# A change to a kernel

A Trainium2 kernel in raw Bass. Each change is traced through the code before it is run; then its result is given, and at the end why.

## The inputs

From the reference program:

~~~python
kernel_name = 'mk_early_fusion_d1_tok_img768_r4_e365ab'
~~~

The reference program's inputs, by name, type and shape:

~~~text
x: float32 [64, 3, 224, 224]
txt: float32 [64, 77, 192]
L0_tok_stem_w: float32 [96, 3, 4, 4]
L0_tok_stem_b: float32 [96]
L0_tok_bn1_g: float32 [96]
L0_tok_bn1_b: float32 [96]
L0_tok_bn1_m: float32 [96]
L0_tok_bn1_v: float32 [96]
L0_tok_off_w: float32 [32, 96, 4, 4]
L0_tok_off_b: float32 [32]
L0_tok_dcn_w: float32 [192, 96, 4, 4]
L0_tok_dcn_b: float32 [192]
L0_tok_bn2_g: float32 [192]
L0_tok_bn2_b: float32 [192]
L0_tok_bn2_m: float32 [192]
L0_tok_bn2_v: float32 [192]
L0_attn_u: float32 [4, 1024, 192]
L0_attn_in_proj_w: float32 [4, 192, 768]
L0_attn_conv_w: float32 [4, 384, 4]
L0_attn_conv_b: float32 [4, 384]
L0_attn_x_proj_w: float32 [4, 384, 44]
L0_attn_dt_proj_w: float32 [4, 12, 384]
L0_attn_dt_proj_b: float32 [4, 384]
L0_attn_A_log: float32 [4, 384, 16]
L0_attn_D: float32 [4, 384]
L0_attn_out_proj_w: float32 [4, 384, 192]
L0_attn_head_w1: float32 [192, 192]
L0_attn_head_b1: float32 [192]
L0_attn_head_w2: float32 [192, 192]
L0_attn_head_b2: float32 [192]
L0_ffn_w1: float32 [768, 192]
L0_ffn_b1: float32 [768]
L0_ffn_w2: float32 [192, 768]
L0_ffn_b2: float32 [192]
~~~

## The kernel

This version passes the check below. Parts that the changes do not touch are left out, as marked.

~~~python
from contextlib import ExitStack
import concourse.bass as bass
from concourse import mybir
ALU = mybir.AluOpType
ACT = mybir.ActivationFunctionType
F32 = mybir.dt.float32
BF16 = mybir.dt.bfloat16
I32 = mybir.dt.int32
U32 = mybir.dt.uint32
EPS = 1e-5
SLOPE = 0.01
D = 192
KLO, KHI = 128, 64
DI = 384
MT = DI // 128
NS = 16
RANK = 12
LAYERS = 4
TXT = 77
GRID = 14
NPOS = GRID * GRID
T = NPOS + TXT
TT = T // 3
CO = 96
HS = 56
TAPS = 16
PIT = HS + 3
NENT = PIT * PIT
QP = NPOS // 2
FH = 768
FM = FH // 128
XDR = 96 + RANK
NY = MT * T
def bcast(ap, parts):
    return ap.unsqueeze(0).to_broadcast([parts] + list(ap.shape))
def program(nc, w, out):
    NB = w["x"].shape[0]
    tab = nc.dram_tensor("tab", [2 * NENT, 4 * CO], F32, kind="Internal").ap()
    h0 = nc.dram_tensor("h0", [NB, T, D], F32, kind="Internal").ap()
    wcd = nc.dram_tensor("wcd", [LAYERS, 128, 6 * DI], F32, kind="Internal").ap()
    pad = nc.dram_tensor("pad", [LAYERS, 128, MT * NS + MT], F32, kind="Internal").ap()
    with ExitStack() as keep:
        sb = lambda n, s, d=F32: keep.enter_context(nc.sbuf_tensor(n, s, d))
# ... lines 44 to 52 left out
def setup(nc, w, c, tab, wcd, pad):
    with ExitStack() as ctx:
        sb = lambda n, s, d=F32: ctx.enter_context(nc.sbuf_tensor(n, s, d))
        sem = lambda n: ctx.enter_context(nc.semaphore(n))
# ... lines 57 to 73 left out
        tot = ctx.enter_context(nc.psum_tensor("tot", [128, 2], F32))
# ... lines 75 to 90 left out
        NZ = 2
# ... lines 92 to 116 left out
        def _(pool):
            nc.gpsimd.memset(zero[:, :], 0.0).then_inc(zeroed, 1)
            nc.gpsimd.memset(b1[:, :], 0.0).then_inc(zeroed, 1)
            nc.gpsimd.memset(m1[:, :], 0.0).then_inc(zeroed, 1)
            nc.gpsimd.memset(c["w1q"][:, :, :], 0.0).then_inc(zeroed, 1)
            nc.gpsimd.memset(c["ones"][:, :], 1.0).then_inc(zeroed, 1)
            nc.gpsimd.memset(onesq[:, :], 1.0).then_inc(zeroed, 1)
        @block.scalar
        def _(act):
            act.wait_ge(step, 2)
            nc.scalar.activation(v1[:, :], v1[:, :], ACT.Sqrt).then_inc(act_step, 1)
            nc.scalar.activation(v2[:, :], v2[:, :], ACT.Sqrt).then_inc(act_step, 1)
            nc.scalar.activation(ab[:, :], c["w1q"][:, :, :].rearrange("p a b -> p (a b)"), ACT.Abs,
                                 accum_out=asum[:, 0:1]).then_inc(act_step, 1)
            act.wait_ge(act_step, 3)
            nc.scalar.activation(ab[:, 0:FM * D], c["w2q"][:, :, :].rearrange("p a b -> p (a b)"), ACT.Abs,
                                 accum_out=asum[:, 1:2]).then_inc(act_step, 1)
            for l in range(LAYERS):
                act.wait_ge(lay_ld, 16 * 10 * (l + 1))
                nc.scalar.activation(pa[:, 0:MT * NS], pa[:, 0:MT * NS], ACT.Exp).then_inc(pa_exp, 1)
        @block.tensor
        def _(pe):
            pe.wait_ge(act_step, 4)
            pe.wait_ge(zeroed, 6)
            nc.tensor.matmul(tot[:, :], onesq[:, :], asum[:, :], start=True, stop=True).then_inc(summed, 1)
# ... lines 142 to 144 left out
            def then(ins):
                n[0] += 1
                ins.then_inc(step, 1)
                dve.wait_ge(step, n[0])
# ... lines 149 to 191 left out
def tokens(nc, w, c, tab, h0, NB):
    with ExitStack() as ctx:
        sb = lambda n, s, d=F32: ctx.enter_context(nc.sbuf_tensor(n, s, d))
        ps = lambda n, s: ctx.enter_context(nc.psum_tensor(n, s, F32))
        sem = lambda n: ctx.enter_context(nc.semaphore(n))
        HR = HS // 2
# ... lines 198 to 201 left out
        G = [sb(f"G{i}", [QP, TAPS, 4, CO]) for i in range(2)]
# ... lines 203 to 234 left out
        PIX = [(0, 5), (5, 5), (10, 4)]
        ROWS = [(0, 8), (8, 8), (16, 8), (24, 4)]
        NCH = len(PIX) + len(ROWS)
        NCV = 2 * NCH
        def walk(eng, head, tail):
            head(0, 0)
            head(1, 1)
            tail(0, 0)
            if NB > 2:
                with eng.Fori(0, (NB - 2) // 2) as i:
                    head(2 * i + 2, 0)
                    tail(2 * i + 1, 1)
                    head(2 * i + 3, 1)
                    tail(2 * i + 2, 0)
            tail(NB - 1, 1)
# ... lines 250 to 299 left out
        def _(pe):
# ... lines 301 to 329 left out
            def tail(b, j):
                for t in range(2):
# ... lines 332 to 343 left out
                    for k in range(TAPS):
                        K = 97 if k == 0 else 96
# ... lines 346 to 351 left out
            def head(b, j):
                n = 0
                for hf in range(2):
                    fills = [(112, ng * CO) for _, ng in PIX] + [(CO, nr * HS) for _, nr in ROWS]
                    for p, cols in fills:
                        act.wait_ge(cv_full, b * NCV + n + 1)
                        nc.scalar.activation(lk[0:p, n % 2, 0:cols], pc[0:p, n % 2, 0:cols], ACT.Copy,
                                             scale=SLOPE).then_inc(cv_leak, 1)
                        n += 1
# ... lines 361 to 376 left out
        def _(dve):
            def head(b, j):
# ... lines 379 to 398 left out
                def then(ins):
                    m[0] += 1
                    ins.then_inc(dstep, 1)
                    dve.wait_ge(dstep, b * 10 + m[0])
# ... lines 403 to 422 left out
                nc.vector.tensor_tensor(wt[j][:, :, 3], r2[:, :, 0], r2[:, :, 1],
                                        ALU.mult).then_inc(idx_done, 1)
            def tail(b, j):
                for t in range(2):
                    dve.wait_ge(g_done[t], (b + 1) * (16 * TAPS))
# ... lines 428 to 433 left out
                    nc.vector.tensor_tensor(g[:, :, 0:2, :], g[:, :, 0:2, :], g[:, :, 2:4, :],
                                            ALU.add).then_inc(ip_step, 1)
                    dve.wait_ge(ip_step, (2 * b + t) * 2 + 2)
                    nc.vector.tensor_tensor(g[:, :, 0, :], g[:, :, 0, :], g[:, :, 1, :],
                                            ALU.add).then_inc(ip_done, 1)
                for t in range(2):
                    dve.wait_ge(dc_leak, 2 * b + t + 1)
# ... lines 441 to 444 left out
NR = 8
AHEAD = 4
HCR = 8
PAIRS = 7
SUMS = PAIRS + 2
FILLS = 12
ONE = 1
def mixer(nc, w, c, h0, wcd, pad, out, NB):
    with ExitStack() as ctx:
        sb = lambda n, s, d=F32: ctx.enter_context(nc.sbuf_tensor(n, s, d))
        ps = lambda n, s: ctx.enter_context(nc.psum_tensor(n, s, F32))
        sem = lambda n: ctx.enter_context(nc.semaphore(n))
        two = lambda n, s, d=F32: [sb(f"{n}{i}", s, d) for i in range(2)]
        NP = NB // 2
        UNITS = 8 * NP
# ... lines 460 to 467 left out
        hw1, hw2 = sb("hw1", [128, 2, D]), sb("hw2", [128, 2, D])
        hb1, fb1 = sb("hb1", [128, 2]), sb("fb1", [128, FM])
        fb2 = sb("fb2", [1, D])
        HI, HT = two("HI", [TT, 3, D]), two("HT", [TT, 3, D])
        OT = sb("OT", [TT, 3, D])
        X0, X1 = two("X0", [128, 276]), two("X1", [128, 277])
        XC, Z, DT, U, YF = (two(n, [128, MT, T]) for n in ("XC", "Z", "DT", "U", "YF"))
        XD = two("XD", [128, T])
        SPL = two("SPL", [96, T], BF16)
        rem, unit = sb("rem", [96, T]), sb("unit", [96, T])
        AB = sb("AB", [128, MT, T])
        tiny, pause, pool_one = sb("tiny", [1, 2]), sb("pause", [1, 4]), sb("pool_one", [1, 1])
# ... lines 480 to 487 left out
        h1 = sb("h1", [128, 2, T])
# ... lines 489 to 493 left out
        pQ = ps("pQ", [128, 2, 512])
# ... lines 495 to 498 left out
        out_st = sem("out_st")
# ... lines 500 to 504 left out
        b_full, c_full, decay, bx_done, scan_done, hc_done, pair_done, y_done = (sem(n) for n in (
            "b_full", "c_full", "decay", "bx_done", "scan_done", "hc_done", "pair_done", "y_done"))
        yf_done, gated = sem("yf_done"), sem("gated")
        q_full, q_act, q_dve = sem("q_full"), sem("q_act"), sem("q_dve")
        f1_done, ot_done, hi_used = sem("f1_done"), sem("ot_done"), sem("hi_used")
# ... lines 510 to 516 left out
        FRONT_LD = 16 * 6
        LN_STEPS = 6
        TURNS = 4
        class Change:
            def __init__(self, pair, before, bank, head, incoming, tail, again):
                self.fills, self.act, self.dve, self.norms, self.nth = before
                self.head, self.incoming, self.tail = head, incoming, tail
                self.pair, self.bank, self.again = pair, bank, again
                self.seq = ""
                self.w1 = self.add("A" * FM, tail is not None)
                self.t1 = self.add("AA", incoming)
                self.h1 = self.add("AA", head is not None)
                self.hd = self.add("DDD", head is not None)
                self.t2 = self.add("AA", head is not None)
                self.w2 = self.add("DDD", tail is not None)
                self.norm2 = self.norms + (1 if incoming else 0)
                self.after = (self.fills + len(self.seq), self.act + self.seq.count("A"), self.dve + self.seq.count("D"),
                              self.norm2 + (0 if head is None else 1), self.nth + (0 if tail is None else 1))
            def add(self, fills, here):
                n = len(self.seq)
                self.seq += fills if here else ""
                return n
            def count(self, n, kind):
                return (self.act if kind == "A" else ONE + self.dve) + self.seq[:n + 1].count(kind)
        FILLS_PAIR, ACTS_PAIR, DVES_PAIR = 2 * (2 + 2 + 3 + 2 + FM + 3), 2 * (2 + 2 + 2 + FM), 2 * (3 + 3)
        def changes(p, incoming):
            before = (FILLS_PAIR * p + TURNS, ACTS_PAIR * p + TURNS, DVES_PAIR * p, 4 * p + 2, 2 * p)
            a = Change(p, before, 0, 0, incoming, None, incoming)
            b = Change(p, a.after, len(a.seq) % 2, 1, incoming, 0, incoming)
            return a, b, Change(p, b.after, (len(a.seq) + len(b.seq)) % 2, None, False, 1, incoming)
        def steps(eng, enter, step, leave):
            enter()
            step(0, 0, 0, 0, False, True, None)
            with eng.Fori(0, LAYERS - 1) as l:
# ... lines 551 to 564 left out
            leave(b, c_)
        XP_FILL = 5
        CONV_AT = {2: (0, 4), 3: (4, 7), 4: (7, 12), 5: (12, 15), 6: (15, 18)}
        LAST_SUMS = {0: 4, 2: 3, 4: 1, 7: 0}
        def pieces(i, late):
            if i <= 7 + late:
                return [i - late] if i > late else []
            return {8: [], 9: [8, 9], 10: [10]}.get(i, [i]) if late else [i]
        SUM_AT = {3: (0,), 5: (2,), 7: (4,), 9: (6,), 12: (8,), 13: (10,), 14: (14,), 15: (12, 15)}
        W2_AT = (9, 11, 13)
        def fbase(u):
            return FILLS * u + 8
        LAST_OUT = fbase(UNITS - 1) + 2
        block = ctx.enter_context(nc.Block())
        @block.sync
        def _(sp):
            sp.wait_ge(zeroed, 7)
            for n, (dst, src) in enumerate(consts):
                sp.dma_start(dst, src).then_inc(const_ld if n < len(consts) - 1 else out_st, 16)
            def load_front(l):
                for dst, src in ((wc[:, :, :].rearrange("p a b -> p (a b)"), wcd[l]),
                                 (wz[:, 0, :], w["in_z"][l, 0:KLO]), (wz[0:KHI, 1, :], w["in_z"][l, KLO:D]),
                                 (xpw[:, :, :], w["xp"][l]), (dtw[96:96 + RANK, :], w["dtw"][l]),
                                 (cdb[:, :], w["cdb"][l])):
                    sp.dma_start(dst, src).then_inc(front_ld, 16)
            def load_h(n, s):
                sp.dma_start(HI[s][:, :, :], h0[n].rearrange("(t q) d -> q t d", q=TT)).then_inc(hi_ld[s], 16)
            def layers(p, u):
                with sp.Fori(0, LAYERS - 1) as l:
                    sp.wait_ge(fr_used, ONE + fbase(8 * p + 2 * l + 1))
                    load_front(l + 1)
                    sp.wait_ge(yf_done, ONE + 8 * p + 2 * l + 1)
                    sp.dma_start(pa[0][:, :], pad[l + 1]).then_inc(pa_ld[0], 16)
                    sp.wait_ge(yf_done, ONE + 8 * p + 2 * l + 2)
                    sp.dma_start(pa[1][:, :], pad[l + 1]).then_inc(pa_ld[1], 16)
                    sp.wait_ge(fr_used, ONE + fbase(8 * p + 2 * l + 2) + 2)
                    sp.dma_start(ow[:, :, :], w["ow"][l + 1]).then_inc(ow_ld, 16)
# ... lines 602 to 607 left out
            if NP > 1:
                with sp.Fori(0, NP - 1) as p:
                    layers(p, 8 * p)
                    for s in range(2):
                        sp.wait_ge(hi_used, 2 * p + s + 1)
                        load_h(2 * p + 2 + s, s)
                    sp.wait_ge(fr_used, ONE + fbase(8 * p + 7))
# ... lines 615 to 621 left out
            layers(NP - 1, UNITS - 8)
            sp.wait_ge(out_st, 16 * (NB + 1))
        @block.gpsimd
        def _(pool):
# ... lines 626 to 628 left out
            nc.gpsimd.memset(dA[:, :, :, :], 0.0).then_inc(zeroed, 1)
            pool.wait_ge(zeroed, 5)
            nc.gpsimd.memset(h1[KHI:KHI + 1, 1, :], 1.0).then_inc(zeroed, 1)
            pool.wait_ge(zeroed, 6)
            nc.gpsimd.memset(unit[:, :], 1.0).then_inc(zeroed, 1)
            pool.wait_ge(zeroed, 7)
            nc.gpsimd.memset(pool_one[:, :], 0.0).then_inc(u_done, ONE)
            def pair(u, j):
                pool.wait_ge(hc_done, ONE + u * NS + 2 * j + 2)
                a, b = (2 * j) % HCR, (2 * j + 1) % HCR
                nc.gpsimd.tensor_tensor(hcr[:, a, :, :], hcr[:, a, :, :], hcr[:, b, :, :], ALU.add).then_inc(pair_done, 1)
                pool.wait_ge(pair_done, u * PAIRS + j + 1)
            def split(u, s):
                hi, x = SPL[s], XD[s]
                n = [0]
                def then(ins):
                    n[0] += 1
                    ins.then_inc(split_step, 1)
                    pool.wait_ge(split_step, u * 5 + n[0])
                pool.wait_ge(fr_used, ONE + (fbase(u - 1) + 2 if not isinstance(u, int) or u else 0) + XP_FILL + 1)
                then(nc.gpsimd.tensor_tensor(hi[:, :], x[0:96, :], unit[:, :], ALU.mult))
                then(nc.gpsimd.tensor_tensor(rem[:, :], x[0:96, :], hi[:, :], ALU.subtract))
                then(nc.gpsimd.tensor_tensor(hi[32:64, :], rem[32:64, :], unit[32:64, :], ALU.mult))
                then(nc.gpsimd.tensor_tensor(hi[64:96, :], rem[64:96, :], unit[64:96, :], ALU.mult))
                then(nc.gpsimd.tensor_tensor(rem[64:96, :], rem[64:96, :], hi[64:96, :], ALU.subtract))
                nc.gpsimd.tensor_tensor(hi[64:96, :], rem[64:96, :], unit[64:96, :], ALU.mult).then_inc(split_done, 1)
                pool.wait_ge(split_done, u + 1)
            def step_size(u, s):
                pool.wait_ge(dt_log, u + 1)
                nc.gpsimd.tensor_tensor(DT[s][:, :, :], DT[s][:, :, :], AB[:, :, :], ALU.add).then_inc(dt_done, 1)
                pool.wait_ge(dt_done, u + 1)
                nc.gpsimd.tensor_tensor(U[s][:, :, :], DT[s][:, :, :], XC[s][:, :, :], ALU.mult).then_inc(u_done, 1)
                pool.wait_ge(u_done, ONE + u + 1)
            def gate(v, s):
                pool.wait_ge(yf_done, ONE + v + 1)
                pool.wait_ge(silu_z, v + 1)
                nc.gpsimd.tensor_tensor(YF[s][:, :, :], YF[s][:, :, :], Z[s][:, :, :], ALU.mult).then_inc(gated, 1)
                pool.wait_ge(gated, v + 1)
            def enter():
                pool.wait_ge(u_done, ONE)
                split(0, 0)
                step_size(0, 0)
            def step(u, s, p, l, has_out, has_front, ch):
                if has_out:
                    gate(u - 1, 1 - s)
                for j in range(PAIRS):
                    if has_front and j == 5:
                        split(u + 1, 1 - s)
                    if has_front and j == 6:
                        step_size(u + 1, 1 - s)
                    pair(u, j)
            steps(pool, enter, step, lambda b, c_: gate(UNITS - 1, 1))
        @block.tensor
        def _(pe):
            pe.wait_ge(const_ld, 16 * (len(consts) - 1))
            pe.wait_ge(out_st, 16)
            pe.wait_ge(zeroed, 7)
            def fill_free(f, n):
                pe.wait_ge(fr_used, ONE + f + n - 1)
            def out_mm(v, f, s, n):
                if n == 0:
                    pe.wait_ge(gated, v + 1)
                fill_free(f, n)
                for k in range(MT):
                    mm = nc.tensor.matmul(pF[:, n, 0:T], ow[:, k, n * 128:(n + 1) * 128], YF[s][:, k, :],
                                          start=(k == 0), stop=(k == MT - 1))
                mm.then_inc(fr_full, 1)
            def conv_mm(f, s, k):
                m, j = k // 6, k % 6
                if j == 0 and (not isinstance(f, int) or f + m):
                    fill_free(f, m)
                rhs = X0[s][:, j:j + T] if j < 4 else X1[s][:, 3 - 2 * (j - 4):3 - 2 * (j - 4) + T]
                mm = nc.tensor.matmul(pF[:, m % 2, 0:T], wc[:, j, m * 128:(m + 1) * 128], rhs,
                                      start=(j == 0), stop=(j == 5))
                if j == 5:
                    mm.then_inc(fr_full, 1)
            def z_mm(f, s, m, n):
                fill_free(f, n)
                o = pF[:, n % 2, 0:T]
                nc.tensor.matmul(o, wz[:, 0, m * 128:(m + 1) * 128], X0[s][:, 3:3 + T], start=True, stop=False)
                nc.tensor.matmul(o, wz[0:KHI, 1, m * 128:(m + 1) * 128], X1[s][0:KHI, 3:3 + T],
                                 start=False, stop=True).then_inc(fr_full, 1)
            def xp_mm(u, f, s, n):
                pe.wait_ge(silu_x, u + 1)
                fill_free(f, n)
                for k in range(MT):
                    mm = nc.tensor.matmul(pF[0:XDR, n % 2, 0:T], xpw[:, k, :], XC[s][:, k, :],
                                          start=(k == 0), stop=(k == MT - 1))
                mm.then_inc(fr_full, 1)
            def dt_mm(f, s, m, n):
                pe.wait_ge(fr_used, ONE + f + XP_FILL + 1)
                fill_free(f, n)
                nc.tensor.matmul(pF[:, n % 2, 0:T], dtw[96:96 + RANK, m * 128:(m + 1) * 128],
                                 XD[s][96:96 + RANK, :], start=True, stop=True).then_inc(fr_full, 1)
            def front_mm(u, f, s, i):
                for k in range(*CONV_AT.get(i, (0, 0))):
# ... lines 725 to 738 left out
            def b_mm(u, s, i):
                pe.wait_ge(bx_done, ONE + u * NS + i)
                nc.tensor.matmul(pB[:, 0:T], sel[:, i, :], SPL[s][:, :], start=True, stop=True).then_inc(b_full, 1)
            def c_mm(u, s, i):
                pe.wait_ge(hc_done, ONE + u * NS + i)
                nc.tensor.matmul(pC[:, 0:T], sel[:, NS + i, :], SPL[s][:, :], start=True, stop=True).then_inc(c_full, 1)
            def y_mm(u, i):
                if i < 2 * PAIRS:
                    pe.wait_ge(pair_done, u * PAIRS + i // 2 + 1)
                else:
                    pe.wait_ge(hc_done, ONE + u * NS + i + 1)
                if i == 0:
                    pe.wait_ge(yf_done, ONE + u)
                y = hcr[:, i % HCR, :, :].rearrange("p m t -> p (m t)")
                nc.tensor.matmul(pY[:, 0:512], ident[:, :], y[:, 0:512], start=(i == 0), stop=(i == NS - 1))
                nc.tensor.matmul(pY[:, 512:NY], ident[:, :], y[:, 512:NY], start=(i == 0),
                                 stop=(i == NS - 1)).then_inc(y_done, 1)
            def q_free(ch, n):
                if n >= 2:
                    k = ch.seq[n - 2]
                    pe.wait_ge(q_act if k == "A" else q_dve, ch.count(n - 2, k))
                else:
                    pe.wait_ge(q_act, ch.act)
                    pe.wait_ge(q_dve, ONE + ch.dve)
            def transposes(bank):
                for h in range(2):
                    for t in range(3):
                        mm = nc.tensor.transpose(pQ[:, (bank + h) % 2, t * TT:(t + 1) * TT],
                                                 xn[:, t, h * 128:(h + 1) * 128], ident[0:TT, 0:TT])
                    mm.then_inc(q_full, 1)
            def ffn_hidden(ch, i):
                if i < FM // 2:
                    for m in range(2 * i, 2 * i + 2):
                        q_free(ch, ch.w1 + m)
                        o = pQ[:, (ch.w1 + m + ch.bank) % 2, 0:T]
                        nc.tensor.matmul(o, c["w1q"][:, 0, m * 128:(m + 1) * 128], xf[:, 0, :], start=True, stop=False)
                        nc.tensor.matmul(o, c["w1q"][0:KHI, 1, m * 128:(m + 1) * 128], xf[0:KHI, 1, :],
                                         start=False, stop=True).then_inc(q_full, 1)
            def change(ch, i, out_base):
                bank = lambda n: (n + ch.bank) % 2
                if ch.incoming and i == 2:
                    pe.wait_ge(xn_done, ch.norms + 1)
                    q_free(ch, ch.t1)
                    q_free(ch, ch.t1 + 1)
                    transposes(bank(ch.t1))
                if ch.head is not None and i == 3:
                    pe.wait_ge(fr_used, ONE + out_base + 2)
                    for m in range(2):
                        R, n = (KLO, KHI)[m], ch.h1 + m
                        q_free(ch, n)
                        o = pQ[0:R, bank(n), 0:T]
                        nc.tensor.matmul(o, hw1[:, 0, m * 128:m * 128 + R], xh[:, 0, :], start=True, stop=False)
                        nc.tensor.matmul(o, hw1[0:KHI, 1, m * 128:m * 128 + R], xh[0:KHI, 1, :],
                                         start=False, stop=True).then_inc(q_full, 1)
                if ch.head is not None and i == 4:
                    pe.wait_ge(q_act, ch.count(ch.h1 + 1, "A"))
                    for k in range(3):
                        n = ch.hd + k
                        q_free(ch, n)
                        o = pQ[0:TT, bank(n), 0:D]
                        nc.tensor.matmul(o, h1[:, 0, k * TT:(k + 1) * TT], hw2[:, 0, :], start=True, stop=False)
                        nc.tensor.matmul(o, h1[0:KHI + 1, 1, k * TT:(k + 1) * TT], hw2[0:KHI + 1, 1, :],
                                         start=False, stop=True).then_inc(q_full, 1)
                if ch.head is not None and i == 8:
                    pe.wait_ge(xn_done, ch.norm2 + 1)
                    q_free(ch, ch.t2)
                    q_free(ch, ch.t2 + 1)
                    transposes(bank(ch.t2))
                if ch.tail is not None and i in W2_AT:
                    k = W2_AT.index(i)
                    pe.wait_ge(f1_done, ch.nth + 1)
                    n = ch.w2 + k
                    q_free(ch, n)
                    o = pQ[0:TT, bank(n), 0:D]
                    for m in range(FM):
                        nc.tensor.matmul(o, f1[:, m, k * TT:(k + 1) * TT], c["w2q"][:, m, :], start=(m == 0), stop=False)
                    nc.tensor.matmul(o, c["ones"][:, 0:TT], fb2[:, :], start=False, stop=True).then_inc(q_full, 1)
            def step(u, s, p, l, has_out, has_front, ch):
                f, o = fbase(u), 1 - s
                for i in range(NS):
                    if i == NS - 2 and has_front:
                        pe.wait_ge(split_done, u + 2)
                    if i < NS - 1:
                        c_mm(u, s, i + 1)
                    elif has_front:
                        c_mm(u + 1, o, 0)
                    if i < NS - 2:
                        b_mm(u, s, i + 2)
                    elif has_front:
                        b_mm(u + 1, o, i - (NS - 2))
                    for k in SUM_AT.get(i, ()):
                        y_mm(u, k)
                    if ch is not None and ch.tail is not None:
                        ffn_hidden(ch, i)
                    if has_out and i < 2:
                        if i == 0:
                            pe.wait_ge(ow_ld, 16 * (4 * p + l + (0 if has_front else UNITS // 2)))
                        out_mm(u - 1, f, o, i)
                    if ch is not None:
                        change(ch, i, f)
                    late = 1 if ch is not None and ch.incoming else 0
                    if has_front:
                        if i == 2 + late:
                            pe.wait_ge(front_ld, FRONT_LD * (4 * p + l + 1))
                            if late:
                                pe.wait_ge(q_act, ch.count(ch.t1 + 1, "A"))
                            elif has_out:
                                pe.wait_ge(fr_used, ONE + f + 2)
                            else:
                                pe.wait_ge(q_act, 4)
                        for k in pieces(i, late):
                            front_mm(u + 1, f + 2, o, k)
# ... lines 851 to 864 left out
            def leave(b, c_):
                f = LAST_OUT
                for n in range(2):
                    out_mm(UNITS - 1, f, 1, n)
                for ch in (b, c_):
                    for i in range(NS):
                        ffn_hidden(ch, i)
                        change(ch, i, f)
            steps(pe, enter, step, leave)
        @block.scalar
        def _(act):
            act.wait_ge(const_ld, 16 * (len(consts) - 1))
            act.wait_ge(zeroed, 7)
            nc.scalar.activation(tiny[:, 1:2], c["ones"][:, 0:1], ACT.Copy).then_inc(fr_used, ONE)
            def evac_head(f):
                for m in range(2):
                    R = (KLO, KHI)[m]
                    act.wait_ge(fr_full, f + m + 1)
                    nc.scalar.activation(xh[0:R, m, :], pF[0:R, m, 0:T], ACT.Copy).then_inc(fr_used, 1)
            def evac_out(f, s):
                act.wait_ge(fr_full, f + 1)
                nc.scalar.activation(X0[s][:, 3:3 + T], pF[:, 0, 0:T], ACT.Copy).then_inc(fr_used, 1)
                act.wait_ge(fr_full, f + 2)
                nc.scalar.activation(X1[s][0:KHI, 3:3 + T], pF[0:KHI, 1, 0:T], ACT.Copy)
                nc.scalar.activation(X1[s][KHI:128, 4:4 + T], pF[KHI:128, 1, 0:T], ACT.Copy).then_inc(fr_used, 1)
            def decays(u, s, i, fresh=False):
                if not fresh:
                    act.wait_ge(scan_done, u * NS + i - (NR - 1))
                for m in range(MT):
                    a = nc.scalar.activation(dA[:, i % NR, m, 1:T], DT[s][:, m, 1:T], ACT.Exp,
                                             scale=pa[s][:, m * NS + i:m * NS + i + 1])
                a.then_inc(decay, 1)
            def z_evac(f, s, m, n):
                act.wait_ge(fr_full, f + n + 1)
                nc.scalar.activation(Z[s][:, m, :], pF[:, n % 2, 0:T], ACT.Copy).then_inc(fr_used, 1)
            def gate_silu(s, f):
                act.wait_ge(fr_used, ONE + f)
                nc.scalar.activation(Z[s][:, :, :], Z[s][:, :, :], ACT.Silu).then_inc(silu_z, 1)
            def log_exp_table():
                act.preload_act_table_set("natural_log_exp_and_others")
            def dt_evac(f, s, m, n):
                act.wait_ge(fr_full, f + n + 1)
                b = cdb[:, MT + m:MT + m + 1]
                nc.scalar.activation(AB[:, m, :], pF[:, n % 2, 0:T], ACT.Abs, bias=b)
                nc.scalar.activation(DT[s][:, m, :], pF[:, n % 2, 0:T], ACT.Relu, bias=b).then_inc(fr_used, 1)
# ... lines 910 to 937 left out
            def rstd(g):
                act.wait_ge(ln_var, g + 1)
                nc.scalar.activation(lg[:, :], var[:, :], ACT.Ln).then_inc(ln_log, 1)
                act.wait_ge(ln_log, g + 1)
                nc.scalar.activation(rs[:, :], lg[:, :], ACT.Exp, scale=-0.5).then_inc(ln_exp, 1)
            def take_x(fills, s, b):
                act.wait_ge(q_full, fills + 1)
                nc.scalar.activation(X0[s][:, 3:3 + T], pQ[:, b, 0:T], ACT.Copy).then_inc(q_act, 1)
                act.wait_ge(q_full, fills + 2)
                nc.scalar.activation(X1[s][0:KHI, 3:3 + T], pQ[0:KHI, 1 - b, 0:T], ACT.Copy)
                nc.scalar.activation(X1[s][KHI:128, 4:4 + T], pQ[KHI:128, 1 - b, 0:T], ACT.Copy).then_inc(q_act, 1)
            def change(ch, i):
                bank = lambda n: (n + ch.bank) % 2
                if ch.tail is not None and i < FM // 2:
                    for m in range(2 * i, 2 * i + 2):
                        n = ch.w1 + m
                        act.wait_ge(q_full, ch.fills + n + 1)
                        nc.scalar.activation(f1[:, m, :], pQ[:, bank(n), 0:T], ACT.Identity,
                                             bias=fb1[:, m:m + 1]).then_inc(q_act, 1)
                if ch.tail is not None and i == 4:
                    act.wait_ge(q_act, ch.count(ch.w1 + FM - 1, "A"))
                    nc.scalar.activation(f1[:, :, :], f1[:, :, :], ACT.Gelu).then_inc(f1_done, 1)
                    log_exp_table()
                if ch.incoming and i == 0:
                    rstd(ch.norms)
                if ch.incoming and i == 2:
                    take_x(ch.fills + ch.t1, ch.head, bank(ch.t1))
                if ch.head is not None:
                    if i == 3:
                        for m in range(2):
                            R, n = (KLO, KHI)[m], ch.h1 + m
                            act.wait_ge(q_full, ch.fills + n + 1)
                            nc.scalar.activation(h1[0:R, m, :], pQ[0:R, bank(n), 0:T], ACT.Relu,
                                                 bias=hb1[0:R, m:m + 1]).then_inc(q_act, 1)
                    if i == 6:
                        rstd(ch.norm2)
                    if i == 9:
                        for m in range(2):
                            R, n = (KLO, KHI)[m], ch.t2 + m
                            act.wait_ge(q_full, ch.fills + n + 1)
                            nc.scalar.activation(xf[0:R, m, :], pQ[0:R, bank(n), 0:T], ACT.Copy).then_inc(q_act, 1)
                if ch.tail is not None and i == NS - 1:
                    act.wait_ge(ot_done, ch.nth + 1)
                    act.dma_start(out[ch.nth].rearrange("(t q) d -> q t d", q=TT), OT[:, :, :]).then_inc(out_st, 16)
            def step(u, s, p, l, has_out, has_front, ch):
                f, o = fbase(u), 1 - s
                for i in range(NS):
                    if i < NS - AHEAD:
                        decays(u, s, i + AHEAD, fresh=isinstance(u, int) and u == 0 and i + AHEAD < NR)
                    elif has_front:
                        if i == NS - AHEAD:
                            act.wait_ge(pa_ld[o], 16 * (4 * p + l + 1))
                        else:
                            act.wait_ge(dt_done, u + 2)
                            for k in {13: (0,), 14: (1, 2), 15: (3,)}[i]:
                                decays(u + 1, o, k)
                    if i == 1 and has_out:
                        evac_out(f, o) if ch is None or ch.head is None else evac_head(f)
                    if ch is not None:
                        change(ch, i)
                    if has_front:
                        if i == 4:
                            act.wait_ge(front_ld, FRONT_LD * (4 * p + l + 1))
                        for k in pieces(i, 1 if ch is not None and ch.incoming else 0):
                            front(u + 1, f + 2, o, k, True)
                    elif i == 8:
                        gate_silu(s, f)
                        log_exp_table()
            def enter():
                log_exp_table()
                for s in range(2):
                    rstd(s)
                    take_x(2 * s, s, 0)
                act.wait_ge(front_ld, FRONT_LD)
                for i in range(NS):
                    front(0, 0, 0, i, False)
                act.wait_ge(dt_done, 1)
                act.wait_ge(pa_ld[0], 16)
                for i in range(AHEAD):
                    decays(0, 0, i, fresh=True)
            def leave(b, c_):
                evac_head(LAST_OUT)
                for ch in (b, c_):
                    for i in range(NS):
                        change(ch, i)
            steps(act, enter, step, leave)
        @block.vector
        def _(dve):
            dve.wait_ge(zeroed, 7)
            for n, q in enumerate((bx_done, hc_done, yf_done, q_dve)):
                nc.vector.memset(pause[:, n:n + 1], 0.0).then_inc(q, ONE)
            def then(ins, g, n):
                ins.then_inc(ln_step, 1)
                dve.wait_ge(ln_step, g * LN_STEPS + n)
            def moments(src, g):
                for t in range(3):
                    last = nc.vector.bn_stats(st6[:, t, :], src[:, t, :])
                then(last, g, 1)
                nc.vector.memset(nt[:, :], 0.0)
                for t in range(3):
                    last = nc.vector.bn_aggr(mv[:, t, :], st6[:, t, :])
                then(last, g, 2)
                nc.vector.tensor_scalar(var[:, :], mv[:, :, 1], EPS, None, ALU.add).then_inc(ln_var, 1)
            def normalize(src, g):
                dve.wait_ge(ln_exp, g + 1)
                then(nc.vector.tensor_tensor(nt[:, :], rs[:, :], rs[:, :], ALU.mult), g, 3)
                then(nc.vector.tensor_tensor(nt[:, :], nt[:, :], var[:, :], ALU.mult), g, 4)
                then(nc.vector.tensor_scalar(nt[:, :], nt[:, :], -0.5, 1.5, ALU.mult, ALU.add), g, 5)
                then(nc.vector.tensor_tensor(rs[:, :], rs[:, :], nt[:, :], ALU.mult), g, 6)
                for t in range(3):
                    nc.vector.tensor_scalar(xn[:, t, 0:D], src[:, t, :], mv[:, t, 0:1], rs[:, t:t + 1],
                                            ALU.subtract, ALU.mult)
                    last = nc.vector.tensor_scalar(xn[:, t, D:256], src[:, t, KLO:D], mv[:, t, 0:1], rs[:, t:t + 1],
                                                   ALU.subtract, ALU.mult)
                last.then_inc(xn_done, 1)
            def bx_op(u, s, i):
                dve.wait_ge(b_full, u * NS + i + 1)
                nc.vector.tensor_tensor(bx[:, i % 2, :, :], U[s][:, :, :],
                                        pB[:, 0:T].unsqueeze(1).to_broadcast([128, MT, T]),
                                        ALU.mult).then_inc(bx_done, 1)
            def scan_op(u, s, i):
                dve.wait_ge(decay, u * NS + i + 1)
                dve.wait_ge(bx_done, ONE + u * NS + i + 1)
                flat = lambda t: t[:, :, :].rearrange("p m t -> p (m t)")
                nc.vector.tensor_tensor_scan(flat(hh[:, i % 2, :, :]), flat(dA[:, i % NR, :, :]),
                                             flat(bx[:, i % 2, :, :]), 0.0, ALU.mult, ALU.add).then_inc(scan_done, 1)
            def hc_op(u, s, i):
                dve.wait_ge(c_full, u * NS + i + 1)
                dve.wait_ge(scan_done, u * NS + i + 1)
                if i >= HCR and i % 2 == 0:
                    dve.wait_ge(y_done, u * SUMS + (i - HCR) // 2 + 1)
                elif i in LAST_SUMS and (not isinstance(u, int) or u):
                    dve.wait_ge(y_done, u * SUMS - LAST_SUMS[i])
                nc.vector.tensor_tensor(hcr[:, i % HCR, :, :], hh[:, i % 2, :, :],
                                        pC[:, 0:T].unsqueeze(1).to_broadcast([128, MT, T]),
                                        ALU.mult).then_inc(hc_done, 1)
            def yf_op(v, s):
                dve.wait_ge(y_done, (v + 1) * SUMS)
                for m in range(MT):
                    last = nc.vector.scalar_tensor_tensor(out=YF[s][:, m, :], in0=XC[s][:, m, :],
                                                          scalar=pa[s][:, MT * NS + m:MT * NS + m + 1],
                                                          in1=pY[:, m * T:(m + 1) * T], op0=ALU.mult, op1=ALU.add)
                last.then_inc(yf_done, 1)
            def change(ch, i):
                s, q, bank = ch.head, ch.tail, lambda n: (n + ch.bank) % 2
                if ch.incoming and i == 0:
                    dve.wait_ge(hi_ld[s], 16 * (ch.pair + 2))
                    moments(HI[s], ch.norms)
                if ch.incoming and i == 1:
                    normalize(HI[s], ch.norms)
                if s is not None and i == 5:
                    for k in range(3):
                        n = ch.hd + k
                        dve.wait_ge(q_full, ch.fills + n + 1)
                        nc.vector.tensor_tensor(HT[s][:, k, :], pQ[0:TT, bank(n), 0:D], HT[s][:, k, :],
                                                ALU.add).then_inc(q_dve, 1)
                    dve.wait_ge(q_dve, ch.count(ch.hd + 2, "D"))
                    moments(HT[s], ch.norm2)
                if s is not None and i == 7:
                    dve.wait_ge(q_full, ch.fills + ch.t1 + (2 if ch.incoming else 0))
                    normalize(HT[s], ch.norm2)
                if q is not None and i - 1 in W2_AT:
                    k = W2_AT.index(i - 1)
                    if k == 0:
                        dve.wait_ge(out_st, 16 * (ch.nth + 1))
                    n = ch.w2 + k
                    dve.wait_ge(q_full, ch.fills + n + 1)
                    nc.vector.tensor_tensor(OT[:, k, :], pQ[0:TT, bank(n), 0:D], HT[q][:, k, :],
                                            ALU.add).then_inc(q_dve, 1)
                    if k == 2:
                        dve.wait_ge(q_dve, ch.count(n, "D"))
                        if ch.again:
                            nc.vector.tensor_copy(HT[q][:, :, :], HI[q][:, :, :]).then_inc(hi_used, 1)
                        nc.vector.memset(pause[:, q:q + 1], 0.0).then_inc(ot_done, 1)
            def step(u, s, p, l, has_out, has_front, ch):
                o = 1 - s
                for i in range(NS):
                    scan_op(u, s, i)
                    if i < NS - 1:
                        bx_op(u, s, i + 1)
                    elif has_front:
                        dve.wait_ge(u_done, ONE + u + 2)
                        bx_op(u + 1, o, 0)
                    hc_op(u, s, i)
                    if i == 0 and has_out:
                        yf_op(u - 1, o)
                    if ch is not None:
                        change(ch, i)
            def enter():
                for s in range(2):
                    dve.wait_ge(hi_ld[s], 16)
                    if s:
                        dve.wait_ge(q_full, 2)
                    moments(HI[s], s)
                    normalize(HI[s], s)
                    nc.vector.tensor_copy(HT[s][:, :, :], HI[s][:, :, :]).then_inc(hi_used, 1)
                dve.wait_ge(u_done, ONE + 1)
                bx_op(0, 0, 0)
            def leave(b, c_):
                yf_op(UNITS - 1, 1)
                for ch in (b, c_):
                    for i in range(NS):
                        change(ch, i)
# ... lines 1141 to 1171 left out
    col = lambda v: v.reshape(LAYERS, MT, 128).transpose(0, 2, 1)
# ... lines 1173 to 1185 left out
def kernel(**inputs):
# ... lines 1187 to 1191 left out
    w = {k: nc.dram_tensor(f"in_{k}", v.shape, mybir.dt.from_np(v.dtype), kind="ExternalInput").ap()
         for k, v in arrays.items()}
    NB = arrays["x"].shape[0]
    out = nc.dram_tensor("out_0", [NB, T, D], F32, kind="ExternalOutput").ap()
# ... lines 1196 to 1199 left out
~~~

## The check

Each version is built for the chip and then run in the instruction-level simulator with its race detector on. The run must end, and the outputs must be finite and agree with the reference within bounds. A version can fail by a data race, a semaphore race, a deadlock, NaN or inf, wrong values, a read of memory that it has not written, or a refusal by the build. The simulator fills memory that was never written with NaN and refuses most reads of bytes that still belong to an earlier tile. The race detector takes semaphore waits and drains, with what follows from them, as order. Queue order serves between TensorE's matmuls and transposes, except in the row-tile case below; on another engine it does not order a compute instruction's write after an earlier compute instruction's read, whatever the distance. It also counts as data races, when nothing orders them, two engines on one PSUM bank and 32-partition quadrant, reads included; two matmuls from different row tiles of one tiling mode into one bank and quadrant; and two Pool instructions in which different Q7 cores both read or both write the same 16 partitions, the cores being counted from each operand's start partition. A wait on an engine's compute instruction covers its earlier compute instructions. Most reads of SBUF or PSUM bytes last written under another tensor's name are refused, padding included.

## Change 1, to the kernel above

~~~diff
--- before.py
+++ after.py
@@ -526,9 +526,9 @@
                 self.w1 = self.add("A" * FM, tail is not None)
                 self.t1 = self.add("AA", incoming)
                 self.h1 = self.add("AA", head is not None)
-                self.hd = self.add("DDD", head is not None)
+                self.hd = self.add("DD", head is not None)
                 self.t2 = self.add("AA", head is not None)
-                self.w2 = self.add("DDD", tail is not None)
+                self.w2 = self.add("DD", tail is not None)
                 self.norm2 = self.norms + (1 if incoming else 0)
                 self.after = (self.fills + len(self.seq), self.act + self.seq.count("A"), self.dve + self.seq.count("D"),
                               self.norm2 + (0 if head is None else 1), self.nth + (0 if tail is None else 1))
@@ -538,7 +538,7 @@
                 return n
             def count(self, n, kind):
                 return (self.act if kind == "A" else ONE + self.dve) + self.seq[:n + 1].count(kind)
-        FILLS_PAIR, ACTS_PAIR, DVES_PAIR = 2 * (2 + 2 + 3 + 2 + FM + 3), 2 * (2 + 2 + 2 + FM), 2 * (3 + 3)
+        FILLS_PAIR, ACTS_PAIR, DVES_PAIR = 2 * (2 + 2 + 2 + 2 + FM + 2), 2 * (2 + 2 + 2 + FM), 2 * (2 + 2)
         def changes(p, incoming):
             before = (FILLS_PAIR * p + TURNS, ACTS_PAIR * p + TURNS, DVES_PAIR * p, 4 * p + 2, 2 * p)
             a = Change(p, before, 0, 0, incoming, None, incoming)
@@ -571,7 +571,7 @@
                 return [i - late] if i > late else []
             return {8: [], 9: [8, 9], 10: [10]}.get(i, [i]) if late else [i]
         SUM_AT = {3: (0,), 5: (2,), 7: (4,), 9: (6,), 12: (8,), 13: (10,), 14: (14,), 15: (12, 15)}
-        W2_AT = (9, 11, 13)
+        W2_AT = (10, 11, 13)
         def fbase(u):
             return FILLS * u + 8
         LAST_OUT = fbase(UNITS - 1) + 2
@@ -637,7 +637,8 @@
                 pool.wait_ge(hc_done, ONE + u * NS + 2 * j + 2)
                 a, b = (2 * j) % HCR, (2 * j + 1) % HCR
                 nc.gpsimd.tensor_tensor(hcr[:, a, :, :], hcr[:, a, :, :], hcr[:, b, :, :], ALU.add).then_inc(pair_done, 1)
-                pool.wait_ge(pair_done, u * PAIRS + j + 1)
+                if j < PAIRS - 1:
+                    pool.wait_ge(pair_done, u * PAIRS + j + 1)
             def split(u, s):
                 hi, x = SPL[s], XD[s]
                 n = [0]
@@ -660,6 +661,7 @@
                 nc.gpsimd.tensor_tensor(U[s][:, :, :], DT[s][:, :, :], XC[s][:, :, :], ALU.mult).then_inc(u_done, 1)
                 pool.wait_ge(u_done, ONE + u + 1)
             def gate(v, s):
+                pool.wait_ge(pair_done, (v + 1) * PAIRS)
                 pool.wait_ge(yf_done, ONE + v + 1)
                 pool.wait_ge(silu_z, v + 1)
                 nc.gpsimd.tensor_tensor(YF[s][:, :, :], YF[s][:, :, :], Z[s][:, :, :], ALU.mult).then_inc(gated, 1)
@@ -793,13 +795,16 @@
                 if ch.head is not None and i == 4:
                     pe.wait_ge(q_act, ch.count(ch.h1 + 1, "A"))
                     for k in range(3):
-                        n = ch.hd + k
-                        q_free(ch, n)
-                        o = pQ[0:TT, bank(n), 0:D]
+                        n, col = ch.hd + k // 2, k % 2 * D
+                        if k % 2 == 0:
+                            q_free(ch, n)
+                        o = pQ[0:TT, bank(n), col:col + D]
                         nc.tensor.matmul(o, h1[:, 0, k * TT:(k + 1) * TT], hw2[:, 0, :], start=True, stop=False)
-                        nc.tensor.matmul(o, h1[0:KHI + 1, 1, k * TT:(k + 1) * TT], hw2[0:KHI + 1, 1, :],
-                                         start=False, stop=True).then_inc(q_full, 1)
-                if ch.head is not None and i == 8:
+                        mm = nc.tensor.matmul(o, h1[0:KHI + 1, 1, k * TT:(k + 1) * TT], hw2[0:KHI + 1, 1, :],
+                                              start=False, stop=True)
+                        if k:
+                            mm.then_inc(q_full, 1)
+                if ch.head is not None and i == 9:
                     pe.wait_ge(xn_done, ch.norm2 + 1)
                     q_free(ch, ch.t2)
                     q_free(ch, ch.t2 + 1)
@@ -807,12 +812,15 @@
                 if ch.tail is not None and i in W2_AT:
                     k = W2_AT.index(i)
                     pe.wait_ge(f1_done, ch.nth + 1)
-                    n = ch.w2 + k
-                    q_free(ch, n)
-                    o = pQ[0:TT, bank(n), 0:D]
+                    n, col = ch.w2 + k // 2, k % 2 * D
+                    if k % 2 == 0:
+                        q_free(ch, n)
+                    o = pQ[0:TT, bank(n), col:col + D]
                     for m in range(FM):
                         nc.tensor.matmul(o, f1[:, m, k * TT:(k + 1) * TT], c["w2q"][:, m, :], start=(m == 0), stop=False)
-                    nc.tensor.matmul(o, c["ones"][:, 0:TT], fb2[:, :], start=False, stop=True).then_inc(q_full, 1)
+                    mm = nc.tensor.matmul(o, c["ones"][:, 0:TT], fb2[:, :], start=False, stop=True)
+                    if k:
+                        mm.then_inc(q_full, 1)
             def step(u, s, p, l, has_out, has_front, ch):
                 f, o = fbase(u), 1 - s
                 for i in range(NS):
@@ -969,9 +977,9 @@
                             act.wait_ge(q_full, ch.fills + n + 1)
                             nc.scalar.activation(h1[0:R, m, :], pQ[0:R, bank(n), 0:T], ACT.Relu,
                                                  bias=hb1[0:R, m:m + 1]).then_inc(q_act, 1)
-                    if i == 6:
+                    if i == 7:
                         rstd(ch.norm2)
-                    if i == 9:
+                    if i == 10:
                         for m in range(2):
                             R, n = (KLO, KHI)[m], ch.t2 + m
                             act.wait_ge(q_full, ch.fills + n + 1)
@@ -1078,37 +1086,36 @@
                                                           scalar=pa[s][:, MT * NS + m:MT * NS + m + 1],
                                                           in1=pY[:, m * T:(m + 1) * T], op0=ALU.mult, op1=ALU.add)
                 last.then_inc(yf_done, 1)
+            def add_tiles(dst, src, k, ch, n):
+                w = k.stop - k.start
+                dve.wait_ge(q_full, ch.fills + n + 1)
+                nc.vector.tensor_tensor(dst[:, k, :], src[:, k, :],
+                                        pQ[0:TT, (n + ch.bank) % 2, 0:w * D].rearrange("p (k d) -> p k d", k=w),
+                                        ALU.add).then_inc(q_dve, 1)
             def change(ch, i):
-                s, q, bank = ch.head, ch.tail, lambda n: (n + ch.bank) % 2
+                s, q = ch.head, ch.tail
                 if ch.incoming and i == 0:
                     dve.wait_ge(hi_ld[s], 16 * (ch.pair + 2))
                     moments(HI[s], ch.norms)
                 if ch.incoming and i == 1:
                     normalize(HI[s], ch.norms)
-                if s is not None and i == 5:
-                    for k in range(3):
-                        n = ch.hd + k
-                        dve.wait_ge(q_full, ch.fills + n + 1)
-                        nc.vector.tensor_tensor(HT[s][:, k, :], pQ[0:TT, bank(n), 0:D], HT[s][:, k, :],
-                                                ALU.add).then_inc(q_dve, 1)
-                    dve.wait_ge(q_dve, ch.count(ch.hd + 2, "D"))
+                if s is not None and i == 6:
+                    for k, n in ((slice(0, 2), ch.hd), (slice(2, 3), ch.hd + 1)):
+                        add_tiles(HT[s], HT[s], k, ch, n)
+                    dve.wait_ge(q_dve, ch.count(ch.hd + 1, "D"))
                     moments(HT[s], ch.norm2)
-                if s is not None and i == 7:
+                if s is not None and i == 8:
                     dve.wait_ge(q_full, ch.fills + ch.t1 + (2 if ch.incoming else 0))
                     normalize(HT[s], ch.norm2)
-                if q is not None and i - 1 in W2_AT:
-                    k = W2_AT.index(i - 1)
-                    if k == 0:
-                        dve.wait_ge(out_st, 16 * (ch.nth + 1))
-                    n = ch.w2 + k
-                    dve.wait_ge(q_full, ch.fills + n + 1)
-                    nc.vector.tensor_tensor(OT[:, k, :], pQ[0:TT, bank(n), 0:D], HT[q][:, k, :],
-                                            ALU.add).then_inc(q_dve, 1)
-                    if k == 2:
-                        dve.wait_ge(q_dve, ch.count(n, "D"))
-                        if ch.again:
-                            nc.vector.tensor_copy(HT[q][:, :, :], HI[q][:, :, :]).then_inc(hi_used, 1)
-                        nc.vector.memset(pause[:, q:q + 1], 0.0).then_inc(ot_done, 1)
+                if q is not None and i == W2_AT[1] + 1:
+                    dve.wait_ge(out_st, 16 * (ch.nth + 1))
+                    add_tiles(OT, HT[q], slice(0, 2), ch, ch.w2)
+                if q is not None and i == W2_AT[2] + 1:
+                    add_tiles(OT, HT[q], slice(2, 3), ch, ch.w2 + 1)
+                    dve.wait_ge(q_dve, ch.count(ch.w2 + 1, "D"))
+                    if ch.again:
+                        nc.vector.tensor_copy(HT[q][:, :, :], HI[q][:, :, :]).then_inc(hi_used, 1)
+                    nc.vector.memset(pause[:, q:q + 1], 0.0).then_inc(ot_done, 1)
             def step(u, s, p, l, has_out, has_front, ch):
                 o = 1 - s
                 for i in range(NS):
~~~

### Trace

1. The hunks in diff order.
- `Change.__init__`: `hd` and `w2` shrink from "DDD" to "DD". This touches the counts for `q_full`, `q_dve` and the `pQ` banks.
- `FILLS_PAIR` and `DVES_PAIR`: the per-pair bases for `q_full` and `q_dve`.
- `W2_AT` goes from (9, 11, 13) to (10, 11, 13).
- `pair`: the self-wait on `pair_done` is dropped for j = 6. `gate` gains `pair_done >= (v + 1) * PAIRS`.
- PE `change`: `hd` puts tiles 0 and 1 in one bank at columns 0 and 192, and tile 2 in the next bank. The `t2` transposes move from i = 8 to 9.
- PE `w2`: the same packing, with `q_full` incremented at k = 1 and 2.
- ACT: `rstd` goes 6 to 7, and the `xf` copy 9 to 10.
- DVE: a new `add_tiles`. The `HT` add goes 5 to 6 and `normalize` 7 to 8. The `OT` adds are at 12 and 14.

2. Sequence counts. Change a (incoming) is AA AA DD AA, 8 fills with 6 A and 2 D. Change b is A×6 AA AA DD AA DD, 16 fills with 12 A and 4 D. Change c is A×6 DD, 8 fills with 6 A and 2 D. The totals are 32, 24 and 8. The constants give 2*(2+2+2+2+6+2) = 32, 2*12 = 24 and 2*4 = 8. Without `incoming`, a and b lose two A each, but only the last pair is like that and `before` needs only earlier pairs. The bases agree.

3. Does the bank parity hold across changes? `len(a.seq) % 2` is 0 and so is 24 % 2, so all three have bank 0. The next pair starts again at 0, and 32 is even. The non-incoming lengths 6 and 14 are even too. Fills n = 0 and 1 of each change wait for every earlier A and D, and the rest wait for fill n-2, which has the same bank. Closed by `q_free`.

4. Does PE issue the fills in `seq` order? For b: `w1` at i = 0..2, `t1` at i = 2 after `ffn_hidden`, `h1` at 3, `hd` at 4, `t2` at 9, `w2` at 10, 11 and 13. The order matches `seq`. In b the offsets are w1 0, t1 6, h1 8, hd 10, t2 12, w2 14.

5. `hd` in b: k = 0 gives n = 10, bank 0, columns 0:192, after `q_free` on fill 8. k = 1 gives n = 10, columns 192:384, and increments `q_full` to fills+11. k = 2 gives n = 11, bank 1, after `q_free` on fill 9, and increments to fills+12. Column 384 of fp32 ends at byte 1536, inside a 2048-byte bank.

Does `start=True` of k = 1 spoil tile 0? It clears the bits of bank 0, not the data (the Trainium skill's PSUM page), and tile 0's group had already ended with `stop=True`. No later matmul accumulates into tile 0, so its values stay. The same reasoning serves `w2`, where k = 0 runs six matmuls plus the bias matmul at i = 10 before k = 1 starts at i = 11.

6. Does any DVE read meet a half-filled bank? `add_tiles` for slice(0, 2) waits `q_full >= fills + hd + 1`, which only the last matmul of k = 1 supplies. That wait covers k = 0 as well. While DVE reads bank 0, PE may write tile 2 in bank 1: a different bank. The next writer of bank 0 is `t2` (n = 12), held by `q_free` on fill 10, kind D, count base + 1. Fill 13 is held by base + 2. The `q_dve` values start from ONE, and `count` adds it.

7. `w2` in b: k = 0 has n = 14 and waits for fill 12 (A, the first `xf` copy). k = 2 has n = 15 and waits for fill 13. k = 1 has no wait but writes the bank that k = 0 already owns, and the consumer waits for k = 1's increment. In c, w2 = 6: n = 6 waits for fill 4 and n = 7 for fill 5, both A. Ordered.

8. Shapes: `dst[:, k, :]` with slice(0, 2) is [91, 2, 192], and `pQ[0:TT, b, 0:384]` rearranged with k = 2 is the same. With slice(2, 3) both are [91, 1, 192]. There is one SBUF and one PSUM input, fp32, and the output is in SBUF. It is legal on VectorE. The in-place `HT` add maps each element to itself.

9. `HT[s]` reaches `moments` after `dve.wait_ge(q_dve, ch.count(ch.hd + 1, "D"))`, the second D. For `OT`, `out_st >= 16*(nth+1)` precedes the first write at i = 12. At i = 14, `count(ch.w2 + 1, "D")` precedes both the copy into `HT[q]` and `ot_done`. ACT's store waits for `ot_done` at i = 15. No read of `HT` is left open when the copy overwrites it.

10. Can the shifted schedule lock up? The chain is: PE i = 4 fills `hd`; DVE i = 6 adds and increments `ln_var`; ACT i = 7 `rstd`; DVE i = 8 `normalize`; PE i = 9 transposes; ACT i = 10 `xf`; PE i = 10 `w2`.
DVE at i = 8 first needs decay 8 (ACT i = 4), b 9 and c 8 (PE i = 7), and `y_done` 1 (sum 0 at PE i = 3). None needs PE i = 9. ACT at i = 7 needs front pieces only up to i = 6, which PE issued by i = 6.
PE at i = 9 runs y_mm(6) before the transposes. It needs pair 3, hence hc 7, from DVE i = 7. ACT at i = 10 does decays(14), needing seven scans, and the pieces of i = 9, which PE issues after its transposes but before its i = 10 wait.
DVE at i = 12 needs `y_done` 3 (PE i = 7) and `q_full` from PE i = 11. At i = 14 it needs `y_done` 4 (PE i = 9) and tile 2 from i = 13. The bodies of `front` and `front_mm` are partly left out, but their call positions are unchanged. In `leave` the same chain runs without the mixer waits. No cycle in the printed lines.

11. `xn` reuse: `normalize` at i = 8 still waits `q_full >= fills + t1 + 2` for an incoming change, which is the end of the `t1` transposes. Non-incoming b waits fills + 6, past a's `t2`. `xf` is overwritten after `q_full` of `t2`, later than the `w1` matmuls that read it. The next change's `w1` waits `q_act >= ch.act`, which includes both `xf` copies.
The activation table at i = 7 is the one `decays` (Exp) of that iteration uses, just before `change`.

12. Pool: pair 6 of unit u-1 reads `hcr` slots 4 and 5 and writes 4. The next Pool step with output opens with `gate(u-1)`, whose new wait is `pair_done >= u*7`, exactly reached by that pair. Before any wait, could an instruction with another core mapping follow? `split` uses operands starting at partitions 32 and 64, so other cores take them.
It comes only at j = 5, after a gate or after pair(u, 0), whose own wait on a later Pool completion covers pair 6. If a step has no gate, pair(u, 0) beside pair 6 starts at partition 0 with the same core mapping and touches slots 0 and 1. `step_size` runs before pair 6 and keeps its own waits.

13. Does anyone else lean on the removed wait? DVE's `hc_op` 4 of the next unit waits `y_done >= u*9 - 1`, eight sums, the eighth being y_mm(12), which waits `pair_done >= 7` of that unit. `hc_op` 5 follows that wait, so slot 5 is free as well. `pair_done` is incremented by Pool alone and in order; no second source can meet a wait. The last gate asks UNITS*7, the full total.

14. Weighing up. No count, bank, shape or order came out wrong. The riskiest new access is the two-tile read `pQ[0:TT, ..., 0:w * D]`, and it is closed by the `q_full` increment only at `if k:` together with `dve.wait_ge(q_full, ch.fills + n + 1)`. The residual risk is in the partly left-out `steps`, `enter` and front code. The forecast is a pass.

Verdict before the run: it passes the check (chance of passing: 91 in 100).

### Result

The version passed the check.

## Why change 1 passed

A near version deadlocked:

~~~text
DeadlockException: Deadlock detected!
simulate(): machine quiescent with 30 timeline(s) still parked — deadlock:
  Core 0: PE waits for DVE, DVE waits for PE.
  The program has branches, so an instruction said to be still to come may never run.
  Core 0: PE is stuck at I-4721 (Matmult, kernel.py:801): q_dve (Sem165) is 1 and must be >= 2. DVE I-9130 (TensorTenso
~~~

From that version to this one (the hunks that bear on the fault; 2 others are left out):

~~~diff
--- before.py
+++ after.py
@@ -527,7 +527,7 @@
                 self.t1 = self.add("AA", incoming)
                 self.h1 = self.add("AA", head is not None)
-                self.hd = self.add("DDD", head is not None)
+                self.hd = self.add("DD", head is not None)
                 self.t2 = self.add("AA", head is not None)
-                self.w2 = self.add("DDD", tail is not None)
+                self.w2 = self.add("DD", tail is not None)
                 self.norm2 = self.norms + (1 if incoming else 0)
                 self.after = (self.fills + len(self.seq), self.act + self.seq.count("A"), self.dve + self.seq.count("D"),
@@ -796,10 +796,13 @@
                     pe.wait_ge(q_act, ch.count(ch.h1 + 1, "A"))
                     for k in range(3):
-                        n = ch.hd + k
-                        q_free(ch, n)
-                        o = pQ[0:TT, bank(n), 0:D]
+                        n, col = ch.hd + k // 2, k % 2 * D
+                        if k % 2 == 0:
+                            q_free(ch, n)
+                        o = pQ[0:TT, bank(n), col:col + D]
                         nc.tensor.matmul(o, h1[:, 0, k * TT:(k + 1) * TT], hw2[:, 0, :], start=True, stop=False)
-                        nc.tensor.matmul(o, h1[0:KHI + 1, 1, k * TT:(k + 1) * TT], hw2[0:KHI + 1, 1, :],
-                                         start=False, stop=True).then_inc(q_full, 1)
+                        mm = nc.tensor.matmul(o, h1[0:KHI + 1, 1, k * TT:(k + 1) * TT], hw2[0:KHI + 1, 1, :],
+                                              start=False, stop=True)
+                        if k:
+                            mm.then_inc(q_full, 1)
                 if ch.head is not None and i == 9:
                     pe.wait_ge(xn_done, ch.norm2 + 1)
@@ -1081,6 +1087,12 @@
                                                           in1=pY[:, m * T:(m + 1) * T], op0=ALU.mult, op1=ALU.add)
                 last.then_inc(yf_done, 1)
+            def add_tiles(dst, src, k, ch, n):
+                w = k.stop - k.start
+                dve.wait_ge(q_full, ch.fills + n + 1)
+                nc.vector.tensor_tensor(dst[:, k, :], src[:, k, :],
+                                        pQ[0:TT, (n + ch.bank) % 2, 0:w * D].rearrange("p (k d) -> p k d", k=w),
+                                        ALU.add).then_inc(q_dve, 1)
             def change(ch, i):
-                s, q, bank = ch.head, ch.tail, lambda n: (n + ch.bank) % 2
+                s, q = ch.head, ch.tail
                 if ch.incoming and i == 0:
                     dve.wait_ge(hi_ld[s], 16 * (ch.pair + 2))
@@ -1089,27 +1101,20 @@
                     normalize(HI[s], ch.norms)
                 if s is not None and i == 6:
-                    for k in range(3):
-                        n = ch.hd + k
-                        dve.wait_ge(q_full, ch.fills + n + 1)
-                        nc.vector.tensor_tensor(HT[s][:, k, :], pQ[0:TT, bank(n), 0:D], HT[s][:, k, :],
-                                                ALU.add).then_inc(q_dve, 1)
-                    dve.wait_ge(q_dve, ch.count(ch.hd + 2, "D"))
+                    for k, n in ((slice(0, 2), ch.hd), (slice(2, 3), ch.hd + 1)):
+                        add_tiles(HT[s], HT[s], k, ch, n)
+                    dve.wait_ge(q_dve, ch.count(ch.hd + 1, "D"))
                     moments(HT[s], ch.norm2)
                 if s is not None and i == 8:
                     dve.wait_ge(q_full, ch.fills + ch.t1 + (2 if ch.incoming else 0))
                     normalize(HT[s], ch.norm2)
-                if q is not None and i - 1 in W2_AT:
-                    k = W2_AT.index(i - 1)
-                    if k == 0:
-                        dve.wait_ge(out_st, 16 * (ch.nth + 1))
-                    n = ch.w2 + k
-                    dve.wait_ge(q_full, ch.fills + n + 1)
-                    nc.vector.tensor_tensor(OT[:, k, :], pQ[0:TT, bank(n), 0:D], HT[q][:, k, :],
-                                            ALU.add).then_inc(q_dve, 1)
-                    if k == 2:
-                        dve.wait_ge(q_dve, ch.count(n, "D"))
-                        if ch.again:
-                            nc.vector.tensor_copy(HT[q][:, :, :], HI[q][:, :, :]).then_inc(hi_used, 1)
-                        nc.vector.memset(pause[:, q:q + 1], 0.0).then_inc(ot_done, 1)
+                if q is not None and i == W2_AT[1] + 1:
+                    dve.wait_ge(out_st, 16 * (ch.nth + 1))
+                    add_tiles(OT, HT[q], slice(0, 2), ch, ch.w2)
+                if q is not None and i == W2_AT[2] + 1:
+                    add_tiles(OT, HT[q], slice(2, 3), ch, ch.w2 + 1)
+                    dve.wait_ge(q_dve, ch.count(ch.w2 + 1, "D"))
+                    if ch.again:
+                        nc.vector.tensor_copy(HT[q][:, :, :], HI[q][:, :, :]).then_inc(hi_used, 1)
+                    nc.vector.memset(pause[:, q:q + 1], 0.0).then_inc(ot_done, 1)
             def step(u, s, p, l, has_out, has_front, ch):
                 o = 1 - s
~~~

The easiest break is PE's `hd` block at i = 4, because DVE now adds into `HT` two iterations later, under `if s is not None and i == 6:`. DVE reaches that add only after `bx_op(u, s, i + 1)` at i = 6, which needs b 7. PE issues b 7 at its own i = 5. So PE must leave i = 4 without waiting for any `hd` add.

`n, col = ch.hd + k // 2, k % 2 * D` with `if k % 2 == 0:` ensures this. Three tiles use two fills, and `q_free` looks two fills back, at the two `h1` fills, both of kind A. ACT has emptied these before `hd` begins.

The near version kept "DDD" and called `q_free(ch, n)` for each of the three tiles. The third call looks back at the first `hd` fill, kind D. In the first change that is ONE + 0 + 1 = 2, matching `q_dve (Sem165) is 1 and must be >= 2`. PE held at i = 4 never issues b 7, so DVE never reaches the add: the reported PE and DVE cycle. The message is cut at I-9130.

With the add at i = 5, as before the change, three fills worked: DVE needed only b 6 and c 5, both issued by PE at i = 4 before `change`. The rule comes from the code: two banks, and in-order streams on both engines.

On a chip. No chip run of this version is shown, and a pass in the simulator leaves that open.

The trace in hindsight. The forecast was right. Step 5 decided it: `hd` waits only on fills 8 and 9 in b, both A, so PE leaves i = 4 without DVE. Step 10 then found no cycle, though it listed "PE i = 4 fills `hd`" without stating that a D wait there would close a loop with DVE at i = 6.

Recounted: 32 fills, 24 A and 8 D per pair; b 9 and c 8 from PE i = 7; eighth sum y_mm(12). The run settles the doubt in step 10 about the shifted schedule, and step 12's moved `pair_done` wait for the checker. Step 11's claim about the activation table, and step 10's use of the front pieces, rested partly on left-out lines.

To carry over. When a consumer of a two-bank buffer moves to a later iteration, check for each producer fill which earlier fill its free-wait names, and whether the engine that empties it still needs something the producer issues only after that wait.
